# A change to a kernel

A Trainium2 kernel in raw Bass. Each change is traced through the code before it is run; then its result is given, and at the end why.

## The inputs

From the reference program:

~~~python
kernel_name = 'mk_recurrent_d2_jaxref_r8_4f5700'
~~~

The reference program's inputs, by name, type and shape:

~~~text
L0_attn_x: float32 [16, 256, 128]
L0_attn_Wq: float32 [128, 512]
L0_attn_Wk: float32 [128, 512]
L0_attn_Wv: float32 [128, 128]
L0_attn_Wg: float32 [128, 128]
L0_attn_Wgk1: float32 [128, 16]
L0_attn_Wgk2: float32 [16, 512]
L0_attn_bgk2: float32 [512]
L0_attn_Wo: float32 [128, 128]
L0_attn_gnw: float32 [32]
L0_ffn_Wg: float32 [8, 128]
L0_ffn_W1: float32 [8, 512, 128]
L0_ffn_b1: float32 [8, 512]
L0_ffn_Wo: float32 [128, 256]
L0_ffn_bo: float32 [128]
L1_attn_w_qkv: float32 [128, 384]
L1_attn_w_proj: float32 [128, 128]
L1_ffn_router_w: float32 [16, 128]
L1_ffn_router_bias: float32 [16]
L1_ffn_bank_mag: float32 [16, 128, 256]
L1_ffn_bank_freq: float32 [16, 128, 256]
L1_ffn_bank_phase: float32 [16, 256]
L1_ffn_bank_down: float32 [16, 256, 128]
L1_ffn_norm_w: float32 [128]
~~~

## The kernel

This version passes the check below. Parts that the changes do not touch are left out, as marked.

~~~python
import concourse.bass as bass
from concourse import mybir
from contextlib import ExitStack
from functools import partial
F32 = mybir.dt.float32
BF16 = mybir.dt.bfloat16
I32 = mybir.dt.int32
ACT = mybir.ActivationFunctionType
ALU = mybir.AluOpType
AX = mybir.AxisListType.X
NT, NB, NG = 32, 16, 8
EXPERTS = (8, 16)
# ... lines 13 to 23 left out
    def at(self, unit, step=None):
        return self.sem, unit * self.per + (self.per if step is None else step + 1)
# ... lines 26 to 31 left out
        before, self.until[i] = self.until[i], until
# ... lines 33 to 35 left out
def build(nc, A, out):
    with ExitStack() as ctx:
# ... lines 38 to 64 left out
        thr, jj, part = cst[:, 664:728], cst[:, 728:808], cst[:, 936:937]
# ... lines 66 to 171 left out
        mf_hi, mf_lo = sig("mf_hi"), sig("mf_lo")
# ... lines 173 to 194 left out
        up = (sig("up0", 4), sig("up1", 4))
        down, y_out = (sig("down0"), sig("down1")), (sig("y_out0"), sig("y_out1"))
        f0_tanh, f0_h = sig("f0_tanh", 2), sig("f0_h", 2)
        f1_act, f1_relu, f1_phase, f1_soft = sig("f1_act", 4), sig("f1_relu", 2), sig("f1_phase", 2), sig("f1_softplus", 2)
# ... lines 199 to 224 left out
        def walk(do):
            def mha(a, b):
                for i in range(a, b):
                    if i % 5 < 3:
                        do["mha1"](i // 5, i % 5)
                    else:
                        do["mha2"](i // 5, i % 5 - 3)
            do["setup"]()
            for g in range(NG + 5):
                do["norm"](0, g)
                if g == 4:
                    do["set_gates"]()
            for t in range(-1, 1):
                for part in range(3):
                    do["gla"](t, part)
            do["route"](0)
            for t in range(1, 7):
                for part in range(3):
                    do["scatter"](0, 3 * (t - 1) + part, 18)
                    if t == 1 and part == 0:
                        do["set_later"]()
                    do["gla"](t, part)
                for c in range(8 * (t - 1) // 6, 8 * t // 6):
                    do["w1"](c)
            do["ffn0_begin"]()
            for g in range(19):
                t = 7 + g
                if t < 20:
                    do["gla"](t, 0)
                do["ffn0"](g, 0)
                do["ffn0"](g, 1)
                if t < 20:
                    do["gla"](t, 1)
                do["ffn0"](g, 2)
                if t < 20:
                    do["gla"](t, 2)
            do["mha_begin"]()
            for g in range(NG + 5):
                do["join"](0, g)
                if g >= 2:
                    do["norm"](1, g - 2)
                if g >= 5:
                    mha(5 * (g - 5) // 2, 5 * (g - 4) // 2)
                if g >= 2:
                    do["norm_end"](g - 2)
            do["route"](1)
            for t in range(7):
                for e in range(18 * t // 7, 18 * (t + 1) // 7):
                    do["scatter"](1, e, 18)
                    mha(20 + e, 21 + e)
                do["mf"](t)
            do["mf"](7)
            do["ffn1_begin"]()
            done, left = 38, 41
            for g in range(21):
                do["ffn1"](g, 0)
                do["ffn1"](g, 1)
                n = -(-left // (19 - g)) if g < 19 else g - 19
# ... lines 283 to 288 stand in the diff
                do["last_join"](g)
            do["end"]()
        block = ctx.enter_context(nc.Block())
        @block.tensor
        def _(eng):
            rings = [Ring(psum[0:4])]
            o_banks, gate_banks = psum[4:6], psum[6:8]
            def bank(key, *until):
                b, before = rings[0].take(*until)
                for w in before:
                    eng.wait_ge(*w)
                bank_of[key] = b
                return b
            mm = partial(eng.matmul, start=True, stop=True, skip_group_check=True)
            def expert_logits(l, g):
                h, E = due(l, LOGITS, g), EXPERTS[l]
                if h is not None:
                    u = 8 * l + h
                    b = bank(("logits", u), l_moved.at(u))
                    eng.wait_ge(*n_moved.at(u))
                    if h == 0:
                        eng.wait_ge(*ld[f"rw{l}"].at(0))
                    for k in range(4):
                        t = 4 * h + k
                        i = mm(b[:, E * k:E * k + E], xnT[:, 128 * t:128 * t + 128], rw[l])
                    i.then_inc(logits.sem, 1)
                    if l == 0:
                        b = bank(("silu", h), silu_done.at(h))
                        if h == 0:
                            eng.wait_ge(*ld["wvg"].at(0))
                        mm(b[:, :], Wvg[:, 128:256], xnT[:, 512 * h:512 * h + 512]).then_inc(silu.sem, 1)
            def normed_turned(l, g):
                h = due(l, TURN, g)
                if h is not None:
                    u = 8 * l + h
                    b = bank(("norm", u), n_moved.at(u))
                    eng.wait_ge(*normed.at(u))
                    if u == 0:
                        eng.wait_ge(*ld["cst"].at(0))
                    for k in range(4):
                        i = eng.transpose(b[:, 128 * k:128 * k + 128], xn[:, 4 * h + k, :], ident)
                    i.then_inc(n_turned.sem, 1)
            def norm(l, g):
# ... lines 332 to 446 left out
                def at(b):
                    return 0 <= b < NB
# ... lines 449 to 475 left out
            def turn(l, g):
                xsb = (xsb0, xsb1)[l][g % 2]
                k = bank(("turn", l, g), x_lo[l].at(g))
                eng.wait_ge(ld_rows[g % 2].sem, 16 * ((0, 9)[l] + g // 2 + 1))
                for j in range(4):
                    i = eng.transpose(k[:, 128 * j:128 * j + 128], xsb[:, 129 * j:129 * j + 128], ident)
                i.then_inc(turned[l].sem, 1)
                if g == 0:
                    eng.wait_ge(*routed[l].at(0, 20))
                    experts_of(l, 0)
# ... lines 486 to 491 left out
            def expert_up(l, g, j):
                W, b = (W1, MF)[l], xTb[g % 2]
                c4 = slice(128 * j, 128 * j + 128)
                if j % 2 == 0:
# ... lines 496 to 498 left out
                    else:
                        bank(("mag", g, j // 2), f1_act.at(g, j))
                        bank(("freq", g, j // 2), f1_act.at(g, j + 1), f1_relu.at(g, j // 2))
# ... lines 502 to 509 left out
                for c in range(4):
                    hi, lo = (Wv[:, z, 128 * c:128 * c + 128] for z in range(2))
                    k = bank_of[(("a", "b"), ("mag", "freq"))[l][c // 2], g, j // 2]
                    o = k[:, 256 * (j % 2) + 128 * (c % 2):256 * (j % 2) + 128 * (c % 2) + 128]
                    mm(o, hi, b[:, 0, c4], stop=False)
                    mm(o, hi, b[:, 1, c4], start=False, stop=False)
                    i = mm(o, lo, b[:, 0, c4], start=False, stop=(l == 1))
                    if l == 0:
                        i = mm(o, b1r[:, 128 * c:128 * c + 128], b1s[:, bass.DynSlice(v * 128, 128)], start=False)
                i.then_inc(up[l].sem, 1)
# ... lines 520 to 542 left out
            def ffn0(g, part):
                if part < 2 and g < 18:
                    expert_up(0, g, 2 * part)
                    expert_up(0, g, 2 * part + 1)
                    if part == 1 and g + 1 < 18:
                        turn(0, g + 1)
# ... lines 549 to 551 left out
            def ffn1(g, part):
                if part < 2 and g < 20:
                    expert_up(1, g, 2 * part)
                    expert_up(1, g, 2 * part + 1)
                    if part == 1 and g + 1 < 20:
                        turn(1, g + 1)
# ... lines 558 to 646 left out
            def project1(b):
                k = bank(("proj", b), s1_done.at(b))
                eng.wait_ge(*m_yt_moved.at(b))
                for u in range(2):
                    i = mm(k[:, 128 * u:128 * u + 128], yT[:, 128 * u:128 * u + 128], Wproj)
                i.then_inc(m_proj.sem, 1)
            def mha1(t, n):
                if t == 0 and n == 0:
                    queries_keys1(0, 0)
                    queries_keys1(0, 1)
                if t < NB:
                    s1_four(t, n)
                if 0 <= t - 1 < NB:
                    s2_four(t - 1, n)
                if n == 0 and 0 <= t - 2 < NB:
                    heads_out(t - 2)
                if n == 1 and 0 <= t - 2 < NB:
                    project1(t - 2)
            def mha2(t, part):
                if part == 0:
                    if t < NB:
                        values1(t)
                    if t + 1 < NB:
                        queries_keys1(t + 1, 0)
                    if t < NB:
                        maxima_turned(t)
                    if 0 <= t - 1 < NB:
                        weigh(t - 1, 0)
                        weigh(t - 1, 1)
                    return
                if t + 1 < NB:
                    queries_keys1(t + 1, 1)
                if 0 <= t - 1 < NB:
                    outputs_turned(t - 1)
            def all_banks():
                r = Ring(psum)
                for i in range(4):
                    r.until[i] = rings[0].until[(rings[0].n + i) % 4]
                r.banks = [rings[0].banks[(rings[0].n + i) % 4] for i in range(4)] + psum[4:8]
                for i in range(2):
                    r.until[4 + i], r.until[6 + i] = (o_y.at(NB - 1, i),), (decay.at(NB - 1, i),)
                rings[0] = r
            def nothing(*_):
# ... lines 690 to 696 stand in the diff
            def table(name):
                if loaded[0] != name:
                    eng.preload_act_table_set(name)
                    loaded[0] = name
            act = eng.activation
            def norm(l, g):
                h = due(l, SCALE, g)
                if h is not None:
                    u = 8 * l + h
                    k, xo = st[u % (8, 4)[l]], xn[:, 4 * h:4 * h + 4, :]
                    eng.wait_ge(*powed.at(u))
                    for j in range(4):
                        act(xo[:, j], xo[:, j], ACT.Identity, scale=k[:, 8 + j:9 + j]).then_inc(normed.sem, 1)
                h = due(l, SQUARE, g)
                if h is not None:
                    u = 8 * l + h
                    eng.wait_ge(*centred.at(u))
                    if u == 8:
                        eng.wait_ge(*s0_done.at(NB - 1))
                    if h >= 2:
                        eng.wait_ge(*varied.at(u - 2, 0))
                    act(sqb[l][h % 2].rearrange("p (t d) -> p t d", t=4), xn[:, 4 * h:4 * h + 4, :], ACT.Square).then_inc(squared.sem, 1)
                h = due(l, CHOOSE, g)
                if h is not None and l == 0:
                    table(TANH_SIN)
                    eng.wait_ge(*silu.at(h))
                    act(s_all[:, 4 * h:4 * h + 4, :].rearrange("p t d -> p (t d)"), bank_of["silu", h][:, :], ACT.Silu).then_inc(silu_done.sem, 1)
            def norm_end(g):
                h = due(1, MOVE, g)
                if h is not None:
                    u = 8 + h
                    eng.wait_ge(*n_turned.at(u))
                    eng.wait_ge(*s0_done.at(2 * h + 1))
                    act(xnT[:, 512 * h:512 * h + 512], bank_of["norm", u][:, :], ACT.Copy).then_inc(n_moved.sem, 1)
            def spread(h):
                table(EXP_LN)
                eng.wait_ge(*chosen[0].at(h, 5))
                act(cexp[:, 128 * h:128 * h + 128], cexp[:, 128 * h:128 * h + 128], ACT.Exp).then_inc(chosen_exp.sem, 1)
            def route(l):
                nh = 32 * EXPERTS[l]
                if l == 1:
                    eng.wait_ge(*varied.at(15))
                eng.wait_ge(*chosen[l].at(1))
# ... lines 740 to 753 left out
            def mf(c):
# ... lines 755 to 821 left out
                def at(b):
                    return 0 <= b < NB
# ... lines 824 to 844 left out
            def hi(l, g):
                eng.wait_ge(*turned[l].at(g))
                if g >= 2:
                    eng.wait_ge(*up[l].at(g - 2))
                elif g == 0:
                    eng.wait_ge(*routed[l].at(0))
                act(xTb[g % 2][:, 0, :], bank_of["turn", l, g][:, :], ACT.Copy).then_inc(x_hi[l].sem, 1)
            def gates0(g, p):
                table(EXP_TANH)
                eng.wait_ge(*up[0].at(g, 2 * p + 1))
# ... lines 855 to 859 left out
            def ffn0(g, part):
                if part < 2 and g < 18:
                    gates0(g, part)
                    if part == 1 and g + 1 < 18:
                        hi(0, g + 1)
            def hidden1(g, p):
# ... lines 866 to 868 left out
                eng.wait_ge(*up[1].at(g, 2 * p + 1))
# ... lines 870 to 878 left out
                act(T[:, cs], bank_of["mag", g, p][:, :], ACT.Tanh).then_inc(f1_act.sem, 1)
                act(U[:, cs], bank_of["freq", g, p][:, :], ACT.Abs).then_inc(f1_act.sem, 1)
            def softplus1(g):
                U = ub[g % 2]
                table(EXP_LN)
                eng.wait_ge(*f1_act.at(g))
# ... lines 885 to 892 left out
            def ffn1(g, part):
# ... lines 894 to 897 left out
                if part == 1 and g < 20:
                    if g + 1 < 20:
                        hi(1, g + 1)
# ... lines 901 to 970 left out
                    act(PT[kt_][:, i, gs[0]:gs[0] + len(gs), :], bank_of["s2", b, n, i][:, :].rearrange("p (g q) -> p g q", q=w), ACT.Exp,
                        scale=8 ** -0.5).then_inc(m_exp.sem, 1)
            def weighed_moved(b):
                eng.wait_ge(*m_pv.at(b, 0))
                if b > 0:
                    eng.wait_ge(*m_ot.at(b - 1))
                act(OT[0], bank_of["pv", b, 0][:, :], ACT.Copy).then_inc(m_pv_act.sem, 1)
            def heads_moved(b):
                eng.wait_ge(*m_yt.at(b))
                if b == 0:
                    eng.wait_ge(*m_set.at(0))
                else:
                    eng.wait_ge(*m_proj.at(b - 1))
                act(yT, bank_of["yt", b][:, 0:256], ACT.Copy).then_inc(m_yt_moved.sem, 1)
            def projected(b):
                eng.wait_ge(*m_proj.at(b))
                eng.wait_ge(*joined.at(b // 2))
                act(s_all[:, 2 * b:2 * b + 2, :].rearrange("p t d -> p (t d)"), bank_of["proj", b][:, 0:256], ACT.Copy).then_inc(s1_done.sem, 1)
            def mha1(t, n):
                if t == 0 and n == 0:
                    heads_hi(0, 0)
                    heads_hi(0, 1)
                if 0 <= t - 1 < NB:
                    exps(t - 1, n)
                if n == 0 and 0 <= t - 2 < NB:
                    heads_moved(t - 2)
                if n == 1 and 0 <= t - 2 < NB:
                    projected(t - 2)
            def mha2(t, part):
                if part == 0:
                    if t < NB:
                        values_moved1(t)
                    if t + 1 < NB:
                        heads_hi(t + 1, 0)
                    if t < NB:
                        maxima_moved(t)
                    if 0 <= t - 1 < NB:
                        weighed_moved(t - 1)
                    return
                if t + 1 < NB:
                    heads_hi(t + 1, 1)
            def nothing(*_):
# ... lines 1013 to 1019 stand in the diff
            red = partial(eng.tensor_reduce, axis=AX)
            def setup():
                eng.wait_ge(*ld["cst"].at(0))
                ts(idt, thr, part, None, ALU.add).then_inc(id_table.sem, 1)
            def set_gates():
                eng.wait_ge(*ld["gk2"].at(0))
                cp(Wgk2b[0:82, :], Wgk2[0:82, :]).then_inc(set_dve.sem, 1)
                tt(trib, tri, ones, ALU.subtract).then_inc(set_dve.sem, 1)
                cp(onesb, ones).then_inc(set_dve.sem, 1)
                eng.wait_ge(*set_dve.at(0, 0))
                tt(Wgk2b[64:81, :], Wgk2[64:81, :], Wgk2b[64:81, :], ALU.subtract).then_inc(set_dve.sem, 1)
            def set_later():
                for o, i in ((identb, ident), (negb, negm_c), (negtb, negm_r)):
                    cp(o, i).then_inc(set_dve.sem, 1)
                for g in range(4):
                    ts(selb[:, g, :], ones, picks[:, g:g + 1], None, ALU.mult).then_inc(set_dve.sem, 1)
                eng.wait_ge(*ld["wo"].at(0))
                eng.wait_ge(*ld["gnw"].at(0))
                ts(Wo, Wo, gnw, None, ALU.mult).then_inc(set_dve.sem, 1)
                eng.wait_ge(*ld["b1"].at(0))
                cp(b1r, b1f).then_inc(set_dve.sem, 1)
                for n, c in enumerate(b_part):
                    eng.wait_ge(*set_dve.at(0, 12 + 2 * n))
                    stt(b1f, b1r, c, b1f, ALU.mult, ALU.add).then_inc(set_dve.sem, 1)
                    eng.wait_ge(*set_dve.at(0, 13 + 2 * n))
                    cp(b1r, b1f).then_inc(set_dve.sem, 1)
            def norm(l, g):
                h = due(l, VARIANCE, g)
                if h is not None:
                    u = 8 * l + h
                    va = st[u % (8, 4)[l]][:, 4:8]
                    eng.wait_ge(*squared.at(u))
                    red(va, sqb[l][u % 2].rearrange("p (t d) -> p t d", t=4), op=ALU.add).then_inc(varied.sem, 1)
                    eng.wait_ge(*varied.at(u, 0))
                    ts(va, va, 1.0 / 128, 1e-5, ALU.mult, ALU.add).then_inc(varied.sem, 1)
                if g < NG:
                    u = 8 * l + g
                    mu = st[u % (8, 4)[l]][:, 0:4]
                    xg, xo = x[:, 4 * g:4 * g + 4, :], xn[:, 4 * g:4 * g + 4, :]
                    eng.wait_ge(*(ld_x[g].at(0) if l == 0 else joined.at(u - 8)))
                    if u >= 8:
                        eng.wait_ge(*normed.at(u - 4))
# ... lines 1062 to 1075 left out
            def logits_taken(l, g):
                h, E = due(l, CHOOSE, g), EXPERTS[l]
                if h is not None:
# ... lines 1079 to 1081 left out
                    if u == 8:
                        eng.wait_ge(*s0_done.at(NB - 1))
                        eng.wait_ge(*up[0].at(17))
# ... lines 1085 to 1188 left out
            def mf(c):
# ... lines 1190 to 1256 left out
                def at(b):
                    return 0 <= b < NB
                if part == 0:
                    if at(t - 1):
                        decays(t - 1)
                    if at(t - 3):
                        states(t - 3)
                    if at(t - 4) and t >= OUTPUTS_EARLY:
                        gated(t - 4)
                elif part == 1:
                    if at(t - 2):
                        masked(t - 2)
                    if at(t + 1):
                        gate_low(t + 1)
                    if at(t - 4) and t < OUTPUTS_EARLY:
                        gated(t - 4)
                    if at(t):
                        gate_sigmoids(t)
                elif at(t - 1):
                    scaled(t - 1)
            def lo(l, g):
                eng.wait_ge(*x_hi[l].at(g))
                tt(xTb[g % 2][:, 1, :], bank_of["turn", l, g][:, :], xTb[g % 2][:, 0, :], ALU.subtract).then_inc(x_lo[l].sem, 1)
            def hidden0(g, p):
                eng.wait_ge(*f0_tanh.at(g, p))
                if p == 0 and g >= 2:
                    eng.wait_ge(*down[0].at(g - 2))
                elif p == 0:
                    eng.wait_ge(zeroed[0].sem, 16 * 9)
                    eng.wait_ge(zeroed[1].sem, 16 * 10)
                stt(hb[g % 2][:, 512 * p:512 * p + 512], thb[p], 1.0, bank_of["a", g, p][:, :], ALU.add, ALU.mult).then_inc(f0_h.sem, 1)
            def biased0(g):
                y, sh = yb0[g % 2], [128, 4, 128]
                eng.wait_ge(*down[0].at(g))
                if g >= 2:
                    eng.wait_ge(stored_y[g % 2].sem, outputs_stored(0, g // 2))
                else:
                    eng.wait_ge(*w1_lo.at(7))
                    eng.wait_ge(*ld["bo"].at(0))
                tt(y.rearrange("p (j d) -> p j d", j=4), bank_of["down", 0, g][:, :].rearrange("p (j d) -> p j d", j=4), bc(bo_b, 1, sh),
                   ALU.add).then_inc(y_out[0].sem, 1)
            def ffn0(g, part):
                if part < 2 and g < 18:
                    hidden0(g, part)
                    if part == 1 and g + 1 < 18:
                        lo(0, g + 1)
# ... lines 1303 to 1308 stand in the diff
                stt(R, U, INV2PI, R, ALU.mult, ALU.add).then_inc(f1_wrap.sem, 1)
                eng.wait_ge(*f1_wrap.at(g, 0))
                ts(U, R, MAGIC, None, ALU.add).then_inc(f1_wrap.sem, 1)
                eng.wait_ge(*f1_wrap.at(g, 1))
# ... lines 1313 to 1319 stand in the diff
                    eng.wait_ge(*f1_wrap.at(g - 2))
                ts(R[:, cs], bank_of["freq", g, p][:, :], 0.0, INV2PI, ALU.max, ALU.mult).then_inc(f1_relu.sem, 1)
            def last_product():
                T, U = tb[1], ub[1]
                eng.wait_ge(*f1_h.at(18))
                eng.wait_ge(*f1_sin.at(19))
                tt(T, T, U, ALU.mult).then_inc(f1_h.sem, 1)
            def ffn1(g, part):
                if part == 0 and g == 20:
                    last_product()
                if part < 2 and g < 20:
# ... lines 1331 to 1338 stand in the diff
                    eng.wait_ge(*fetched(0, g))
                    for j in range(4):
                        stt(Y[:, 0, j], Y[:, 1, j], q_[:, j:j + 1], Y[:, 0, j], ALU.mult, ALU.add).then_inc(j_summed.sem, 1)
            def last_join(g):
                h = g - 4
                if 0 <= h < NG:
                    ya = cbuf[h][:, 512:1024]
                    s = s_all[:, 4 * h:4 * h + 4, :].rearrange("p t d -> p (t d)")
                    eng.wait_ge(*j_tanh.at(8 + h))
                    eng.wait_ge(*s1_done.at(2 * h + 1))
                    stt(ya, ya, 2.0, s, ALU.mult, ALU.mult).then_inc(j_gated.sem, 1)
                    xg = x[:, 4 * h:4 * h + 4, :].rearrange("p t d -> p (t d)")
                    eng.wait_ge(*j_gated.at(h))
                    tt(xg, xg, ya, ALU.add).then_inc(last_joined.sem, 1)
                h = g - 2
                if 0 <= h < NG:
                    ms = st[4 + h % 4][:, 0:4]
                    eng.wait_ge(*j_sq.at(h))
                    stt(ms, ms, 1.0 / 128, wts[1][0][:, 4 * h:4 * h + 4], ALU.mult, ALU.add).then_inc(j_dve.sem, 1)
                if g < NG:
                    Y, q_ = cbuf[g].rearrange("p (k t d) -> p k t d", k=2, t=4), wts[1][1][:, 4 * g:4 * g + 4]
                    eng.wait_ge(*fetched(1, g))
                    for j in range(4):
                        stt(Y[:, 0, j], Y[:, 1, j], q_[:, j:j + 1], Y[:, 0, j], ALU.mult, ALU.add).then_inc(j_summed.sem, 1)
                    if g == 0:
                        eng.wait_ge(*ld["nw"].at(0))
                    eng.wait_ge(*j_summed.at(8 + g))
                    tt(Y[:, 1], Y[:, 0], bc(nw, 1, [128, 4, 128]), ALU.mult).then_inc(j_nw.sem, 1)
            def mha_begin():
                for i in range(2):
                    eng.wait_ge(stored_y[i].sem, outputs_stored(0, 9))
                eng.wait_ge(*pn.at(NB - 1))
                eng.wait_ge(*s0_done.at(NB - 1))
                for b in negM:
                    eng.memset(b, 0.0).then_inc(m_set.sem, 1)
                for b in Ve:
                    eng.memset(b, 0.0).then_inc(m_set.sem, 1)
                eng.wait_ge(*m_set.at(0, 3))
                for b in Ve:
                    eng.memset(b[:, :, :, 8:9], 1.0).then_inc(m_set.sem, 1)
            def heads_split(b, half):
                for n in (2 * half, 2 * half + 1):
# ... lines 1381 to 1389 left out
                    eng.wait_ge(*m_s1.at(b, 4 * n + i))
                    if n == 0 and i == 0:
                        if b >= 2:
                            eng.wait_ge(*m_neg.at(b - 2))
                        else:
                            eng.wait_ge(*m_set.at(0))
                    red(negM[b % 2][:, u, 32 * i + gs[0]:32 * i + gs[0] + len(gs)], kv_, op=ALU.max, negate=True).then_inc(m_max.sem, 1)
            def weighed_moved(b):
                eng.wait_ge(*m_pv.at(b, 1))
                if b > 0:
                    eng.wait_ge(*m_ot.at(b - 1))
                else:
                    eng.wait_ge(*m_set.at(0))
                cp(OT[1], bank_of["pv", b, 1][:, :]).then_inc(m_pv_dve.sem, 1)
            def heads(b):
                for u in range(2):
                    k = bank_of["ot", b, u][:, :].rearrange("p (h c) -> p h c", c=32)
                    r = ry[:, 16 * u:16 * u + 16]
                    eng.wait_ge(*m_ot.at(b, u))
                    if u == 0 and b > 0:
                        eng.wait_ge(*m_yt.at(b - 1))
                        eng.wait_ge(*m_y.at(b - 1))
                    eng.reciprocal(r, k[:, :, 8:9].rearrange("p h o -> p (h o)")).then_inc(m_y.sem, 1)
                    eng.wait_ge(*m_y.at(b, 2 * u))
                    tt(yt[:, 128 * u:128 * u + 128].rearrange("p (h c) -> p h c", h=16), k[:, :, 0:8], bc(r, 2, [128, 16, 8]), ALU.mult).then_inc(m_y.sem, 1)
            def mha1(t, n):
                if t == 0 and n == 0:
                    heads_split(0, 0)
                    heads_split(0, 1)
                if t < NB:
                    maxima(t, n)
            def mha2(t, part):
                if part == 0:
                    if t + 1 < NB:
                        heads_split(t + 1, 0)
                    if 0 <= t - 1 < NB:
                        weighed_moved(t - 1)
                    return
                if t + 1 < NB:
                    heads_split(t + 1, 1)
                if 0 <= t - 1 < NB:
                    heads(t - 1)
            def nothing(*_):
# ... lines 1433 to 1439 stand in the diff
            def setup():
                eng.memset(half, -0.5).then_inc(set_pool.sem, 1)
                eng.memset(zero, 0.0).then_inc(set_pool.sem, 1)
                eng.wait_ge(*ld["cst"].at(0))
                eng.wait_ge(*set_pool.at(0, 1))
                eng.tensor_copy(zero_id, pads).then_inc(padded.sem, 1)
                for b in range(2):
                    eng.memset(g1T[b][0:96, :], 1.0).then_inc(set_pool.sem, 1)
                eng.memset(smask, 1.0).then_inc(set_pool.sem, 1)
                eng.wait_ge(*set_pool.at(0, 4))
                eng.memset(smask.rearrange("p (c i) -> p c i", i=64)[:, :, 0:1], 0.0).then_inc(set_pool.sem, 1)
                for b in bufV:
                    eng.memset(b, 0.0).then_inc(set_pool.sem, 1)
            def set_later():
                eng.wait_ge(*ld["wo0"].at(0))
                eng.tensor_scalar(Wo0, Wo0, 0.5, None, ALU.mult).then_inc(set_pool.sem, 1)
                eng.wait_ge(*ld["proj"].at(0))
                eng.tensor_scalar(Wproj, Wproj, 0.5, None, ALU.mult).then_inc(set_pool.sem, 2)
            def begin0():
                set_later()
                ids(0, 0)
            def power(o, n):
                return tt(o, o, half[:, 0:n], ALU.pow)
            def norm(l, g):
                h = due(l, VARIANCE, g)
                if h is not None:
                    u = 8 * l + h
                    k = st[u % (8, 4)[l]]
                    eng.wait_ge(*varied.at(u))
                    if u == 0:
                        eng.wait_ge(*set_pool.at(0, 0))
                    tt(k[:, 8:12], k[:, 4:8], half[:, 0:4], ALU.pow).then_inc(powed.sem, 1)
            def route(l):
                eng.wait_ge(*chosen[l].at(1))
                eng.memset(RS[l]["onesc"], 1.0).then_inc(routed_ones.sem, 1)
            def part_multiplied(k):
                t = 1 + k // 3
                return gate2.at(t) if k % 3 == 0 else vv.at(t - 1) if k % 3 == 1 else qk.at(t - 1)
            def fifth_multiplied(i):
                t, r = i // 5, i % 5
                return m_s2.at(t - 1, 4 * r + 3) if r < 3 else m_pv.at(t - 1) if r == 3 else m_ot.at(t - 1)
            def scatter(l, i, n):
# ... lines 1482 to 1504 left out
            def ids(l, g):
                if g >= 4:
                    eng.wait_ge(stored_y[g % 2].sem, outputs_stored(l, g // 2 - 1))
                eng.wait_ge(ld_rows[g % 2].sem, 16 * ((0, 9)[l] + g // 2 + 1))
                b = (xsb0, xsb1)[l][g % 2].bitcast(I32).rearrange("p (j d) -> p j d", j=4)[:, :, 128:129].rearrange("p j o -> p (j o)")
                eng.tensor_copy(yid[g % 4], b).then_inc(ids_moved[l].sem, 1)
# ... lines 1511 to 1517 left out
            def experts0(g, part):
                if part == 0 and g + 1 < GROUPS[0]:
                    ids(0, g + 1)
# ... lines 1521 to 1533 left out
            def gla(t, part):
                if part == 0 and 0 <= t - 4 < NB:
                    output_gates(t - 4)
                if part == 1 and 0 <= t - 1 < NB:
                    chunk_ends(t - 1)
            def ffn1(g):
                if g < 20:
                    R = rbuf[g % 2]
                    eng.wait_ge(*f1_relu.at(g))
                    for c in range(2):
                        rc = R.rearrange("p (j c q) -> p j c q", j=4, c=2)[:, :, c, :]
                        pc = pht[:, 80 * c + 4 * g:80 * c + 4 * g + 4]
                        tt(rc, rc, bc(pc, 2, [128, 4, 128]), ALU.add).then_inc(f1_phase.sem, 1)
            def product1(g):
                T, U = tb[g % 2], ub[g % 2]
                eng.wait_ge(*f1_sin.at(g))
                tt(T, T, U, ALU.mult).then_inc(f1_h.sem, 1)
            def experts1(g, part):
                if part == 0 and 1 <= g < 20:
                    product1(g - 1)
                if part == 0 and g + 1 < GROUPS[1]:
                    ids(1, g + 1)
                if part == 1:
                    ffn1(g)
                if part == 2 and g >= 1:
                    store(1, g - 1)
            def join(l, g):
                h = g - 1
                if 0 <= h < NG:
                    ya = cbuf[h][:, 512:1024]
                    xg, s = (a[:, 4 * h:4 * h + 4, :].rearrange("p t d -> p (t d)") for a in (x, s_all))
                    eng.wait_ge(*j_tanh.at(h))
                    eng.wait_ge(*s0_done.at(2 * h + 1))
                    tt(ya, ya, s, ALU.mult).then_inc(joined.sem, 1)
                    eng.wait_ge(*joined.at(h, 0))
                    tt(xg, xg, ya, ALU.add).then_inc(joined.sem, 1)
            def last_join(g):
                h = g - 2
                if 0 <= h < NG:
                    ms = st[4 + h % 4][:, 0:4]
                    eng.wait_ge(*j_dve.at(h))
                    power(ms, 4).then_inc(j_pow.sem, 1)
            def nothing(*_):
# ... lines 1577 to 1583 stand in the diff
            xd = A["x"].rearrange("(t p) d -> p t d", p=128)
            od = out.rearrange("(t p) d -> p t d", p=128)
            def setup():
                dma(x[:, 0:4, :], xd[:, 0:4, :]).then_inc(ld_x[0].sem, 16)
                dma(cst, A["cst"]).then_inc(ld["cst"].sem, 16)
                for g in range(1, NG):
                    dma(x[:, 4 * g:4 * g + 4, :], xd[:, 4 * g:4 * g + 4, :]).then_inc(ld_x[g].sem, 16)
                for name, o, a in (("rw0", rw[0], "rw0"), ("gk1", Wgk1, "Wgk1"), ("gk2", Wgk2[0:82, :], "Wgk2"), ("wq", Wq, "Wq"),
                                   ("wk", Wk, "Wk"), ("wvg", Wvg, "Wvg"), ("wo", Wo, "Wo"), ("gnw", gnw, "gnw"), ("b1", b1f, "b1"), ("sel", b1s, "sel"),
                                   ("wo0", Wo0, "Wo0"), ("bo", bo_b, "bo")):
                    dma(o, A[a]).then_inc(ld[name].sem, 16)
                eng.wait_ge(*padded.at(0))
                for l, G in enumerate(GROUPS):
                    for o in range(0, G * 512, 1024):
                        dma(xs[l][o:o + 1024, :].rearrange("(p r) d -> p (r d)", p=128), zero).then_inc(zeroed[l].sem, 16)
                for name, o, a in (("v", Wv, "Wv"), ("proj", Wproj, "Wproj"), ("rw1", rw[1], "rw1"), ("rb", rb, "rb"), ("nw", nw, "nw")):
                    dma(o, A[a]).then_inc(ld[name].sem, 16)
                for c in range(8):
                    if c >= 2:
                        eng.wait_ge(*w1_lo.at(c - 2))
                    dma(yb0[c % 2], A["W1"][:, 512 * c:512 * c + 512]).then_inc(ld_w1[c % 2].sem, 16)
            def rows(l, g):
                b = (xsb0, xsb1)[l][g % 2]
                src = xs[l][512 * g:512 * g + 512, :].rearrange("(j p) d -> p j d", p=128)
                if g >= 2:
                    eng.wait_ge(*turned[l].at(g - 2))
                    eng.wait_ge(*ids_moved[l].at(g - 2))
                dma(b.rearrange("p (j d) -> p j d", j=4), src).then_inc(ld_rows[g % 2].sem, 16)
            def begin(l):
                for i in range(16):
                    eng.wait_ge(*last_scatter(l, i))
                eng.wait_ge(*routed[l].at(0))
                rows(l, 0)
                rows(l, 1)
            def ffn(l, g):
                if g + 2 < GROUPS[l]:
                    rows(l, g + 2)
            def experts0(g, part):
                if part == 2:
                    ffn(0, g)
            def experts1(g, part):
                if part == 2:
                    ffn(1, g)
            def mha_begin():
                eng.wait_ge(*s0_done.at(NB - 1))
                for i in range(2):
                    eng.wait_ge(stored_y[i].sem, outputs_stored(0, 9))
            def route(l):
                if l == 1:
                                        dma(phe[0:16, :], A["phase"]).then_inc(ld["phase"].sem, 16)
            def mf(c):
                if c >= 2:
                    eng.wait_ge(*mf_lo.at(c - 2))
                else:
                    eng.wait_ge(*routed[1].at(0))
                dma(rbuf[c % 2], A["MF"][:, 1024 * c:1024 * c + 1024]).then_inc(ld_mf[c % 2].sem, 16)
                if c == 1:
                    dma(DN, A["DN"]).then_inc(ld["DN"].sem, 16)
            def fetch(l, g):
                Y = cbuf[g].rearrange("p (k t d) -> p k t d", k=2, t=4)
                for k in range(2):
                    src = ys[l][4096 * k + 512 * g:4096 * k + 512 * g + 512, :].rearrange("(t p) d -> p t d", p=128)
                    dma(Y[:, k], src).then_inc(ld_x[g].sem, 16)
            def join(l, g):
                if g == 0:
                    eng.wait_ge(*pn.at(NB - 1))
                    for h in range(NG):
                        fetch(l, h)
                    dma(Wqk, A["Wqk"]).then_inc(ld["qk"].sem, 16)
            def last_join(g):
                if g == 0:
                    for i in range(2):
                        eng.wait_ge(stored_y[i].sem, outputs_stored(1, 10))
                    for h in range(NG):
                        fetch(1, h)
                h = g - 5
                if 0 <= h < NG:
                    eng.wait_ge(*last_joined.at(h))
                    dma(od[:, 4 * h:4 * h + 4, :], x[:, 4 * h:4 * h + 4, :]).then_inc(stored.sem, 16)
            def end():
                eng.wait_ge(stored.sem, 16 * NG)
            def nothing(*_):
# ... lines 1666 to 1672 stand in the diff
    c = np.ascontiguousarray
    a["x"] = c(v["L0_attn_x"].reshape(4096, 128))
    a["Wq"], a["Wk"] = c(v["L0_attn_Wq"]), c(v["L0_attn_Wk"])
    a["Wvg"] = c(np.concatenate([v["L0_attn_Wv"], v["L0_attn_Wg"]], axis=1))
    w1, w2, b2 = v["L0_attn_Wgk1"], v["L0_attn_Wgk2"], v["L0_attn_bgk2"][None, :]
    z1, z2 = np.zeros((128, 16), np.float32), np.zeros((16, 512), np.float32)
    a["Wgk1"] = c(np.concatenate([w1, z1, w1, z1, w1], axis=1))
    a["Wgk2"] = c(np.concatenate([w2, z2, w2, z2, w2, b2, b2], axis=0))
    a["Wo"] = c(v["L0_attn_Wo"])
    a["gnw"] = c(np.tile(v["L0_attn_gnw"], 4)[:, None])
    a["rw0"] = c(v["L0_ffn_Wg"].T)
    a["W1"] = c(v["L0_ffn_W1"].transpose(2, 0, 1).reshape(128, 4096))
    pad = np.zeros((104, 1), np.float32)
    a["b1"] = c(np.concatenate([np.tile(v["L0_ffn_b1"], (3, 1)), np.tile(pad, (1, 512))]))
    a["sel"] = c(np.concatenate([np.tile(np.repeat(np.eye(8), 128, axis=1), (3, 1)), np.tile(pad, (1, 1024))]).astype(mybir.dt.np(BF16)))
    a["Wo0"] = c(v["L0_ffn_Wo"].T.reshape(2, 128, 128).transpose(1, 0, 2))
    a["bo"] = c(np.broadcast_to(v["L0_ffn_bo"], (128, 128)))
    a["Wv"], a["Wproj"] = c(v["L1_attn_w_qkv"][:, 256:]), c(v["L1_attn_w_proj"])
    a["Wqk"] = c(np.tile(v["L1_attn_w_qkv"][:, :256].reshape(128, 32, 1, 8), (1, 1, 4, 1)).reshape(128, 1024))
    a["rw1"] = c(v["L1_ffn_router_w"].T)
    a["rb"] = c(np.broadcast_to(v["L1_ffn_router_bias"], (128, 16)))
    mf = np.concatenate([v["L1_ffn_bank_mag"].transpose(1, 0, 2), v["L1_ffn_bank_freq"].transpose(1, 0, 2)], axis=2)
    a["MF"] = c(mf.reshape(128, 16 * 512))
    a["phase"] = c(v["L1_ffn_bank_phase"])
    a["DN"] = c(v["L1_ffn_bank_down"].reshape(16, 2, 128, 128).transpose(2, 0, 1, 3).reshape(128, 4096))
    a["nw"] = c(np.broadcast_to(v["L1_ffn_norm_w"], (128, 128)))
    i = np.arange(128)
    later = i[:, None] < i[None, :]
    one = np.ones((128, 1))
    cst = [np.eye(128), later, np.ones((128, 128)), np.equal(i[:, None] // 32, i[None, :] // 32) / 32,
           np.where(later, -1e30, 0.0), one * (8 - np.arange(8)), one * (16 - np.arange(16)),
           one * (128 * np.arange(64)), one * np.arange(80), np.where(later.T, -1e30, 0.0), one * i[:, None],
           np.equal(i[:, None] % 32, np.arange(4)),
           -one * (i[:, None] % 32 >= 16), -one * (i[:, None] // 8 % 2),
           i[:, None] % 64 <= np.arange(64), -one * (i[:, None] >= 8), -one * (i[:, None] >= 16), one * 1e-5,
           8192 + 8 * i[:, None] + np.arange(8), 0 * one, 0 * one]
    a["cst"] = c(np.concatenate([z.astype(np.float32) for z in cst], axis=1))
    return a
def kernel(**inputs):
    import numpy as np
    import concourse.bacc as bacc
    from concourse import mybir as mb
    from concourse.bass_utils import run_bass_kernel_spmd as run
# ... lines 1716 to 1724 left out
~~~

## The check

Each version is built for the chip and then run in the instruction-level simulator with its race detector on. The run must end, and the outputs must be finite and agree with the reference within bounds. A version can fail by a data race, a semaphore race, a deadlock, NaN or inf, wrong values, a read of memory that it has not written, or a refusal by the build. The simulator fills memory that was never written with NaN and refuses most reads of bytes that still belong to an earlier tile.

## Change 1, to the kernel above

~~~diff
--- before.py
+++ after.py
@@ -283,6 +283,7 @@
                 mha(done, done + (n + 1) // 2)
                 do["ffn1"](g, 2)
                 mha(done + (n + 1) // 2, done + n)
+                do["wrap"](g)
                 done, left = done + n, left - n
             mha(done, 90)
             for g in range(NG + 5):
@@ -690,7 +691,7 @@
                 pass
             walk({"setup": nothing, "set_gates": nothing, "set_later": nothing, "norm": norm, "norm_end": norm_end, "gla": gla, "route": route, "scatter": nothing, "w1": nothing,
                   "ffn0_begin": lambda: turn(0, 0), "ffn0": ffn0, "mha_begin": all_banks, "join": nothing, "last_join": nothing, "mha1": mha1, "mha2": mha2,
-                  "mf": nothing, "ffn1_begin": lambda: turn(1, 0), "ffn1": ffn1, "end": nothing})
+                  "mf": nothing, "ffn1_begin": lambda: turn(1, 0), "wrap": nothing, "ffn1": ffn1, "end": nothing})
         @block.scalar
         def _(eng):
             loaded = [None]
@@ -1013,7 +1014,7 @@
                 pass
             walk({"setup": nothing, "set_gates": nothing, "set_later": nothing, "norm": norm, "norm_end": norm_end, "gla": gla, "route": route, "scatter": nothing, "w1": w1,
                   "ffn0_begin": lambda: hi(0, 0), "ffn0": ffn0, "mha_begin": nothing, "join": join, "last_join": last_join, "mha1": mha1, "mha2": mha2,
-                  "mf": mf, "ffn1_begin": lambda: hi(1, 0), "ffn1": ffn1, "end": nothing})
+                  "mf": mf, "ffn1_begin": lambda: hi(1, 0), "wrap": nothing, "ffn1": ffn1, "end": nothing})
         @block.vector
         def _(eng):
             tt, ts, stt, cp = eng.tensor_tensor, eng.tensor_scalar, eng.scalar_tensor_tensor, eng.tensor_copy
@@ -1303,6 +1304,8 @@
                 if part == 2 and g >= 1:
                     biased0(g - 1)
             def wrap1(g):
+                if g == 20:
+                    return
                 U, R = ub[g % 2], rbuf[g % 2]
                 eng.wait_ge(*f1_soft.at(g))
                 eng.wait_ge(*f1_phase.at(g))
@@ -1313,7 +1316,7 @@
                 stt(U, U, MAGIC, R, ALU.subtract, ALU.subtract).then_inc(f1_wrap.sem, 1)
             def relu1(g, p):
                 R, cs = rbuf[g % 2], slice(512 * p, 512 * p + 512)
-                eng.wait_ge(*f1_act.at(g, 2 * p + 1))
+                eng.wait_ge(*up[1].at(g, 2 * p + 1))
                 if p == 0 and g < 2:
                     eng.wait_ge(*mf_lo.at(7))
                 elif p == 0:
@@ -1331,8 +1334,6 @@
                     relu1(g, part)
                 if part == 1 and g + 1 < 20:
                     lo(1, g + 1)
-                if part == 2 and g < 20:
-                    wrap1(g)
             def join(l, g):
                 if g < NG:
                     Y, q_ = cbuf[g].rearrange("p (k t d) -> p k t d", k=2, t=4), wts[0][1][:, 4 * g:4 * g + 4]
@@ -1433,7 +1434,7 @@
                 pass
             walk({"setup": setup, "set_gates": set_gates, "set_later": set_later, "norm": norm, "norm_end": norm_end, "gla": gla, "route": route, "scatter": nothing, "w1": w1,
                   "ffn0_begin": lambda: lo(0, 0), "ffn0": ffn0, "mha_begin": mha_begin, "join": join, "last_join": last_join, "mha1": mha1, "mha2": mha2,
-                  "mf": mf, "ffn1_begin": lambda: lo(1, 0), "ffn1": ffn1, "end": nothing})
+                  "mf": mf, "ffn1_begin": lambda: lo(1, 0), "wrap": wrap1, "ffn1": ffn1, "end": nothing})
         @block.gpsimd
         def _(eng):
             tt = eng.tensor_tensor
@@ -1577,7 +1578,7 @@
                 pass
             walk({"setup": setup, "set_gates": nothing, "set_later": nothing, "norm": norm, "norm_end": nothing, "gla": gla, "route": route, "scatter": scatter, "w1": nothing,
                   "ffn0_begin": begin0, "ffn0": experts0, "mha_begin": nothing, "join": join, "last_join": last_join, "mha1": nothing, "mha2": nothing,
-                  "mf": nothing, "ffn1_begin": lambda: ids(1, 0), "ffn1": experts1, "end": nothing})
+                  "mf": nothing, "ffn1_begin": lambda: ids(1, 0), "wrap": nothing, "ffn1": experts1, "end": nothing})
         @block.sync
         def _(eng):
             dma = eng.dma_start
@@ -1666,7 +1667,7 @@
                 pass
             walk({"setup": setup, "set_gates": nothing, "set_later": nothing, "norm": nothing, "norm_end": nothing, "gla": nothing, "route": route, "scatter": nothing, "w1": nothing,
                   "ffn0_begin": lambda: begin(0), "ffn0": experts0, "mha_begin": mha_begin, "join": join, "last_join": last_join, "mha1": nothing,
-                  "mha2": nothing, "mf": mf, "ffn1_begin": lambda: begin(1), "ffn1": experts1, "end": end})
+                  "mha2": nothing, "mf": mf, "ffn1_begin": lambda: begin(1), "wrap": nothing, "ffn1": experts1, "end": end})
 def _layout(v):
     import numpy as np
     a = {}
~~~

### Trace

1. The diff, hunk by hunk.
- `walk`: adds `do["wrap"](g)` after the second `mha(...)` call in the `for g in range(21)` loop.
- Tensor and scalar tables: `"wrap": nothing`.
- Vector `wrap1`: returns for g == 20. It touches `ub[g % 2]`, `rbuf[g % 2]`, `f1_soft`, `f1_phase` and `f1_wrap`.
- Vector `relu1`: the wait on `f1_act.at(g, 2 * p + 1)` becomes a wait on `up[1].at(g, 2 * p + 1)`. It touches PSUM bank `("freq", g, p)` and `rbuf[g % 2]`.
- Vector `ffn1`: the `wrap1(g)` call at part 2 is removed.
- Vector table: `"wrap": wrap1`. GpSimd and sync tables: `"wrap": nothing`.

2. Tables and guard. All five tables hold the key `"wrap"`, and `nothing(*_)` takes the argument g. The old call ran for g = 0..19. The new call runs for g = 0..20 and returns at 20. The number of `f1_wrap` increments is therefore three per group for 20 groups, as before. No new operand or buffer appears.

3. Semaphore arithmetic for `relu1`. `at` returns `unit * per + (per if step is None else step + 1)`. Both `up[1]` and `f1_act` have per = 4.
- g = 0, p = 0: old wait `f1_act >= 2`, new wait `up1 >= 2`.
- g = 0, p = 1: old `f1_act >= 4`, new `up1 >= 4`.
- g = 10, p = 1: 44 on either semaphore.
- g = 19, p = 1: 80 on either semaphore.

`expert_up(l, g, j)` ends with `i.then_inc(up[l].sem, 1)`, once for each j = 0..3. So `up1 >= 4g + 2p + 2` means that j = 2p and j = 2p + 1 are complete.

4. Is the freq bank fully written when `relu1` reads it? In `expert_up`, c = 2, 3 go to `("freq", g, j // 2)` at columns `256 * (j % 2) + 128 * (c % 2)`. j = 2p fills columns 0..255 and j = 2p + 1 fills columns 256..511. The increment is attached to the last matmul. The Trainium skill page "TensorE: Matmul & The Clock Gate" states that matmuls start and end in program order, so one increment on the last is sound. The write-then-read order is held by the new wait itself.

5. Is the bank reused too early? `bank(("freq", g, j // 2), f1_act.at(g, j + 1), f1_relu.at(g, j // 2))` makes the next taker wait for both readers. Neither count changed, so TensorE cannot overwrite the bank under either read.

6. Who else reads this bank? The scalar `hidden1(g, p)` does:
`eng.wait_ge(*up[1].at(g, 2 * p + 1))`
`act(T[:, cs], bank_of["mag", g, p][:, :], ACT.Tanh).then_inc(f1_act.sem, 1)`
`act(U[:, cs], bank_of["freq", g, p][:, :], ACT.Abs).then_inc(f1_act.sem, 1)`
For p = 0 these are steps 0 and 1, and for p = 1 steps 2 and 3. The ring release confirms it: mag is released at step j and freq at step j + 1, with j = 2p. The removed wait `f1_act.at(g, 2p + 1)` was therefore the completion of the Abs read of the whole freq bank.

7. Does anything else order the Abs read against `ts(R[:, cs], bank_of["freq", g, p][:, :], ...)`? Both engines now start from the same `up1` value.
- The other waits in `relu1` are `mf_lo.at(7)` for p = 0, g < 2, and `f1_wrap.at(g - 2)` for p = 0, g >= 2. The first belongs to the `mf` phase before `ffn1_begin`. The second is vector work on group g - 2.
- For p = 1 there is no further wait.
- Earlier vector waits cannot stand in. Before `relu1(0, 0)` comes `lo(1, 0)`, which waits on `x_hi[1].at(0)`, and the scalar `hi(1, 0)` precedes `hidden1(0, 0)`.
- `relu1(g, 0)` and `relu1(g, 1)` are adjacent on the vector queue, since `walk` calls parts 0 and 1 with no `mha` between them. `lo(1, g + 1)` comes after `relu1(g, 1)`.
- In the reverse direction, lines 866 to 868 and 870 to 878 of `hidden1` are left out. No printed scalar line waits on `f1_relu`, and a wait on the same (g, p) would have deadlocked the passing version.

So from g = 0, p = 0, ScalarE and VectorE both read all 128 partitions and 512 columns of one bank with no order between them.

8. Does read against read matter in PSUM? The Trainium skill page "PSUM — Partial Sum Buffer" states that any two different engines on one bank and quadrant collide, a ScalarE read with a VectorE read included, and that colliding readers mostly get wrong data. The Tanh on the mag bank goes first on ScalarE, so the two reads may miss each other in time on a given schedule. No semaphore separates them, though. This is an unordered pair on one PSUM bank, present in all 40 (g, p) trips.

9. Does `R` stay protected? `relu1(g, 0)` overwrites `rbuf[g % 2]`. Its readers for g - 2 are the GpSimd phase add and `wrap1(g - 2)`. `wrap1` waits on `f1_phase.at(g)`, and `relu1` waits on `f1_wrap.at(g - 2)`. For g = 2 that value is 3, and for g = 19 it is 54 with three increments per group. For g < 2 the `mf` staging use is covered by `mf_lo.at(7)`. `relu1(g, 1)` follows that wait on the same queue. The dropped wait played no part in this chain.

10. Can the later `wrap1` deadlock? It now sits after the second half of the `mha` steps on the vector queue. For g = 0, n = ceil(41 / 19) = 3, so the first half is `mha(38, 40)` and the second is `mha(40, 41)`. `wrap1(0)` moves behind step 40.
- Its inputs, `f1_soft` and `f1_phase`, come from work placed earlier in `walk`, so they are only further behind it.
- A cycle needs a consumer of `f1_wrap.at(g)` placed before a second-half `mha` instruction that VectorE depends on.
- On GpSimd, `product1(g - 1)` runs at part 0 of trip g and waits on `f1_sin.at(g - 1)`, after `wrap1(g - 1)` in `walk` order.
- The scalar Sin step is in left-out lines (885 to 897 and after 900), so its position cannot be checked.

No cycle follows from the printed lines.

11. New neighbours of `wrap1`. It follows `maxima`, `weighed_moved` or `heads`, and it precedes `relu1(g + 1, 0)`, which writes the other `rbuf`. Its internal read-after-write steps keep `f1_wrap.at(g, 0)` and `f1_wrap.at(g, 1)`. For g = 19, n = 0, so the position equals the old one, and `last_product` keeps its waits on `f1_h.at(18)` and `f1_sin.at(19)`. The allocation lines are left out, so aliasing with attention buffers is not traced.

12. Weighing. The one fault the printed lines show is the unordered ScalarE Abs read and VectorE `ts` read of bank `("freq", g, p)`. The missing order holds on every schedule and is first met at g = 0, p = 0. A deadlock from the moved `wrap1` is only a possibility tied to unseen lines and ranks below it. The forecast is a PSUM bank conflict reported as a data race.

Verdict before the run: it fails with a data race (chance of passing: 17 in 100).

### Result

The version failed with a data race.

~~~text
PsumBankConflict: PSUM bank conflict (core 0): Activation READ(bank5) and the earlier DVE READ(bank5) both use PSUM bank 5, partitions 0-31, and nothing orders them: the earlier instruction is DVE instruction #752 and engine Activation is only synchronized with DVE instructions through #751.
Prior Instruction I-21885 : DVE TensorScalarPtr wait:S[mf_lo]>=8 out=[dt.float32@arena_set+32836:[[53208, 128], [1, 512]]] in=[dt.float32@bank5_set:[[512, 128], [1, 512]], 0, 0.15915494309189535] op0=AluOpType.max reverse0=False op1=AluOpType.mult reverse1=False apply_transpose=False is_tensor_scalar_addr=False is_scalar_tensor_tensor=False is_tensor_tensor_scan=False negate_second_output=False  update:S[f1_relu]++1
Current Instruction I-19230 : ACT Activation out=[dt.float32@arena_set+6144:[[53208, 128], [1, 512]]] in=[dt.float32@bank5_set:[[512, 128], [1, 512]], 0, 1, 0] func=ActivationFunctionType.Abs  update:S[f1_act]++1
~~~

## Trying a fix

Steps 6 to 8 found this fault. `PsumBankConflict` pairs DVE I-21885, the `f1_relu` read of bank5, with ACT I-19230, the Abs read that increments `f1_act`. DVE #752 is the earlier instruction, and Activation is synchronized only through #751. Restoring `relu1`'s wait supplies the missing order.

~~~diff
--- before.py
+++ after.py
@@ -1317,5 +1317,5 @@
             def relu1(g, p):
                 R, cs = rbuf[g % 2], slice(512 * p, 512 * p + 512)
-                eng.wait_ge(*up[1].at(g, 2 * p + 1))
+                eng.wait_ge(*f1_act.at(g, 2 * p + 1))
                 if p == 0 and g < 2:
                     eng.wait_ge(*mf_lo.at(7))
~~~

The wait on `f1_act.at(g, 2 * p + 1)` puts every `relu1` read after the Abs read of the same bank, as in the passing kernel, and no count changes. The moved `wrap1` stays. Its risk is a deadlock if a left-out ScalarE Sin waits on `f1_wrap` before the second `mha` half. Sin likely stands in the next trip beside Tanh, so a pass is expected. Chance of passing: 85 in 100.

The patched version passed the check.

The run confirms that `relu1`'s restored wait on `f1_act` cures the fault and that the moved `wrap1` brings no deadlock in the simulator; the patched version was not run on a chip. The patch gives up the earlier start of `relu1`, which must again follow the Abs read, and keeps the later `wrap1`. The forecast's place for the Sin was a guess at left-out lines, and the pass does not prove it.

## Why change 1 failed

The deciding rule is in the Trainium skill page "PSUM — Partial Sum Buffer": two engines on one bank and quadrant at once collide, read against read included. Before the change, `relu1`'s wait on `f1_act.at(g, 2 * p + 1)` kept the two reads apart. It covered the matmul writes as well, because Abs itself starts after them. By that page a chip would also be harmed when the reads overlap, with status 1004 and mostly wrong data (not run).

The trace in hindsight. Steps 6 to 8 decided it: they identified the removed wait as the completion of the Abs read and applied the bank rule to two readers.

Step 7's claim that "a wait on the same (g, p) would have deadlocked the passing version" holds: lines 866 to 868 and 870 to 878 all stand before the Abs, and `relu1` there waited for the Abs. The same step rested on left-out lines of `hidden1`, and the message settles that they give no order for this pair.

Steps 10 and 11 also rested on left-out lines. The patched version keeps the moved `wrap1` and passed, so in the simulator neither the possible deadlock nor an aliasing race appears.

To carry over. When a PSUM reader's wait is moved from another engine's semaphore to the producing matmul's semaphore, list every other engine that reads or writes that bank in the same quadrant. The old wait may have been what kept two engines' accesses to one bank and quadrant apart, and two reads count as well.
